# A change to a kernel

A Trainium2 kernel in raw Bass. Each change is traced through the code before it is run; then its result is given, and at the end why.

## The inputs

From the reference program:

~~~python
kernel_name = 'mk_rec_standalone_d1_rec_r8_85f9b7'
~~~

The reference program's inputs, by name, type and shape:

~~~text
r_sequence_ids: int32 [2048, 200]
r_retrieved_indices: int32 [2048, 50]
L0_rec_item_embeddings: float32 [12500, 512]
L0_rec_W_rec: float32 [512, 512]
L0_rec_b_rec: float32 [512]
L0_rec_gate_W: float32 [512, 1024]
L0_rec_gate_b: float32 [512]
L0_rec_proj_W: float32 [12500, 512]
L0_rec_proj_b: float32 [12500]
~~~

## The kernel

This version passes the check below. Parts that the changes do not touch are left out, as marked.

~~~python
from collections import deque
from contextlib import ExitStack
import concourse.bass as bass
from concourse import mybir
F32 = mybir.dt.float32
F16 = mybir.dt.float16
I32 = mybir.dt.int32
U8 = mybir.dt.uint8
ALU = mybir.AluOpType
ACT = mybir.ActivationFunctionType
AX = mybir.AxisListType
P = 128
G = 512
KH = 4
H = 512
QUAD = 4
UNIT = 8
RING = 6
STAGE = 3
CVT = 3
SLOT = 2
GROUPS = 7
LANES = 2
LANE = 4
SUMMED = 4
NORM = 14
NORM_CHUNKS = 7
ROWS = 4
ROW_SLOTS = 3
BANKS = 5
COUNT_BANKS = 3
ABSENT = 512.0
F16_TOP = 14
EXP_BIAS = 127
USER, TURN, GATE = range(3)
FIRST_TURN = [(kind, m) for kind in (TURN, USER, GATE) for m in range(KH)]
FIRST_USER = [(kind, m) for kind in (USER, TURN, GATE) for m in range(KH)]
ORDER = {0: FIRST_TURN, 1: FIRST_TURN, 2: FIRST_USER, 3: FIRST_USER}
PASS = {
    0: dict(pool=10, pieces=(8, 9, 10, 11, 12, 13, 14, 15, 21, 22, 23, 24), square=16, sum=17, high=18, low=19,
            mix=26, fsum=28, flow=29),
    1: dict(pool=32, pieces=(33, 33, 34, 34, 35, 35, 36, 36, 42, 43, 44, 45), square=37, sum=38, high=39, low=40,
            mix=46, fsum=48, flow=48),
}
LOGITS = {
    2: dict(pool=96, pieces=(100, 102, 104, 106, 112, 113, 114, 115, 124, 126, 128, 130), square=117, sum=119, high=120,
            low=122, mix=132, fsum=137, flow=139),
    3: dict(pool=150, pieces=(152, 154, 156, 158, 256, 257, 258, 259, 268, 270, 272, 274), square=261, sum=263, high=264,
            low=266, mix=276, fsum=281, flow=283),
}
WEIGHTS = dict(square=(3, 4), sum=5, high=(6, 7), low=(6, 7))
ADDS_PASS = (0, 26, 52, 126)
class Plan:
    def __init__(self, seq_len, top_k, users, items, hidden):
        self.seq_len, self.top_k = seq_len, top_k
        self.users, self.items, self.hidden = users, items, hidden
        self.low_seq = seq_len - P
        self.chunks = -(-items // P)
        self.pairs = self.chunks // 2
        self.groups = users // G
        self.blocks = users // P
        self.quads = G // QUAD
        self.units = G // UNIT
        self.width = next(n for n in range(512, 0, -1) if items % n == 0)
        self.strips = items // self.width
        self.rounds = top_k // SLOT
        self.copies = 32
        assert self.chunks == 2 * self.pairs == NORM * NORM_CHUNKS and hidden == H
        assert self.groups == 4 and self.rounds * SLOT == top_k
        assert self.items + self.copies - 1 <= self.chunks * P
        self.place_batches()
    def quads_by(self, i, half=1):
        return max(0, min(self.quads, (2 * i + half - 5) * self.quads // 90))
    def units_by(self, i):
        return min(self.units, self.quads_by(i + 1) // 2 + 1)
    def place_batches(self):
# ... lines 77 to 80 left out
        lane = LANE // SLOT
        free = deque((group, None) for group in range(LANES * lane, GROUPS))
        free += [(group, ("lane", 1)) for group in range(lane, LANES * lane)]
        free.append((GROUPS, ("low",)))
        late = deque()
        uses = [0] * (GROUPS + 4)
        done = 0
        for batch in self.batches:
            while not free:
                b, r = self.adds[done]
                group = self.group_of[b, r]
                if group == GROUPS and done >= ADDS_PASS[3]:
                    self.mid_until = done + 1
                else:
                    free.append((group, ("add", done)))
                if done == ADDS_PASS[2] + 4:
# ... lines 97 to 109 left out
def pooling_program(nc, pl, ids, ret_ids, emb, w_rec_t, b_rec, w_gate_t, b_gate, proj_t, proj_b,
                    emb_parts, pool_dram, ret_dram, out):
    NQ, NP, NG, NB, K = pl.chunks, pl.pairs, pl.groups, pl.blocks, pl.top_k
    NS, W = pl.strips, pl.width
    GROUP_BLOCKS = G // P
    TURNS = 3 * NS
    STEPS = [(t, j) for t in range(TURNS) for j in range(2 * GROUP_BLOCKS if t < NS else GROUP_BLOCKS)]
    LAST = len(STEPS)
    def ended(t):
        return sum(1 for turn, j in STEPS if turn <= t)
    def group_of_step(t, j):
        return j // GROUP_BLOCKS if t < NS else t // NS + 1
    with ExitStack() as scope:
        def sem(name):
            return scope.enter_context(nc.semaphore(name))
        def sb(name, shape, dt):
            return scope.enter_context(nc.sbuf_tensor(name, shape, dt))
# ... lines 127 to 146 left out
        fused_unscale = sb("fused_unscale", [P, NG], F32)
# ... lines 148 to 150 left out
        out_scale = sb("out_scale", [P, 2, 2], F32)
        def part_of(tile, at, bytes_, dt):
            return tile[:, at:at + bytes_].bitcast(dt)
# ... lines 154 to 198 left out
        SW = KH * W
# ... lines 200 to 216 left out
        pooled_ps = scope.enter_context(nc.psum_tensor("pooled_ps", [P, KH, 512], F32))
        count_ps = scope.enter_context(nc.psum_tensor("count_ps", [P, COUNT_BANKS, 512], F32))
        spare_ps = scope.enter_context(nc.psum_tensor("spare_ps", [P, 512], F32))
# ... lines 220 to 289 left out
        def wait_pair(eng, p):
            g, i = divmod(p, NP)
            if i == NP - 1:
                eng.wait_ge(pooled_done, KH * (g + 1))
            else:
                eng.wait_ge(pair_pooled, g * (NP - 1) + i + 1)
        def ring_loads(p):
            return sum(1 for q in range(NP, p + 1) if q % RING == p % RING)
        def wait_ret_stored(eng, block):
            if block < SUMMED:
                eng.wait_ge(lane_stored[block], 16)
            else:
                eng.wait_ge(ret_stored[block % 2], 16 * ((block - SUMMED) // 2 + 1))
        def lane_landed(block, a):
            turns = 1 if block < LANES else block - LANES + 2
            return 16 * turns * len(range(a, K, LANE))
        def adds_by_pass(g, i):
            if g <= 0:
                return 0
            return ADDS_PASS[g - 1] + min(ADDS_PASS[g] - ADDS_PASS[g - 1], (i + 1) * (ADDS_PASS[g] - ADDS_PASS[g - 1]) // 47)
        def adds_by_block(n):
            return min(len(pl.adds), ADDS_PASS[NG - 1] + max(0, n - 3) * 2 // 3)
# ... lines 312 to 316 left out
        def _(sp):
            def load_ids(g):
                if g > 0:
                    sp.wait_ge(ids_ready, g)
                sp.dma_start(raw, ids[:, g]).then_inc(ids_in, 16)
            def load_stage(i):
                sp.dma_start(stage[:, i % STAGE], table[:, 2 * i:2 * i + 2]).then_inc(stage_in[i % STAGE], 16)
            def store_parts(i):
                sp.wait_ge(low_made, i + 1)
                sp.dma_start(parts[:, 2 * i:2 * i + 2], ring_v[:, i % RING]).then_inc(ring_stored[i % RING], 16)
            def load_parts(p):
                i = p % NP
                wait_pair(sp, p - RING)
                if p - RING < NP:
                    sp.wait_ge(ring_stored[p % RING], 16 * ((p - RING) // RING + 1))
                sp.wait_ge(ring_stored[i % RING], 16 * (i // RING + 1))
                sp.dma_start(ring_v[:, p % RING], parts[:, 2 * i:2 * i + 2]).then_inc(ring_in[p % RING], 16)
            def store_pool(g):
                sp.wait_ge(pooled_moved, KH * (g + 1))
                sp.dma_start(pool_dram[g], pool_out).then_inc(pool_stored, 16)
            def load_pool(g):
                sp.wait_ge(pool_stored, 16 * (g + 1))
                if g > 0:
                    sp.wait_ge(fused_low, g)
                else:
                    sp.wait_ge(weight_low, 2)
                sp.dma_start(pool_t, pool_dram[g]).then_inc(pool_in, 16)
            def load_strip(t):
                c = t % NS
                if t >= 2:
                    sp.wait_ge(strip_low, t - 1)
                sp.dma_start(strip[:, t % 2], proj[:, :, c * W:(c + 1) * W]).then_inc(strip_in[t % 2], 16)
            def load_bias(t):
                c = t % NS
                if t >= 2:
                    sp.wait_ge(logits_moved, ended(t - 2))
                sp.dma_start(bias[:, t % 2], proj_b.rearrange("(a n) -> a n", a=1)[:, c * W:(c + 1) * W]
                             .broadcast_to((P, W))).then_inc(bias_in[t % 2], 16)
# ... lines 355 to 366 left out
                if i >= STAGE:
                    store_parts(i - STAGE)
                load_stage(i)
                if i == 20:
                    load_ids(2)
            for i in range(NP - STAGE, NP):
                store_parts(i)
            for g in range(1, NG):
                for i in range(NP):
                    load_parts(g * NP + i)
                    if i == 12:
                        store_pool(g - 1)
                    if i == 20 and g == 1:
                        load_ids(3)
                    if g == NG - 1:
                        if i == 4:
                            sp.wait_ge(cvt_made, (NG - 1) * NP)
                            sp.dma_start(raw_rec, w_rec_t.rearrange("(k p) n -> p k n", p=P)).then_inc(rec_in, 16)
                            sp.dma_start(raw_gate, w_gate_t.rearrange("(k p) n -> p k n", p=P)).then_inc(gate_in, 16)
                        if i == 14:
                            load_pool(0)
                        if i == 35:
                            load_pool(1)
                        if i == 34:
                            sp.wait_ge(cvt_made, (NG - 1) * NP + strip_pairs)
                            load_strip(0)
                            load_strip(1)
            sp.wait_ge(cvt_made, (NG - 1) * NP + bias_pairs)
            load_bias(0)
            load_pool(2)
            store_pool(NG - 1)
            for t in range(TURNS):
                if t + 2 < TURNS:
                    load_strip(t + 2)
                if t == 18:
                    load_pool(3)
                if t + 1 < TURNS:
                    load_bias(t + 1)
        @block0.gpsimd
        def _(pool):
            source = emb.rearrange("p (c h) -> (p c) h", h=H)
            def column(block, n):
                return bass.IndirectOffsetOnAxis(ret_rows[:, block * K + n:block * K + n + 1], 0)
            def gather_batch(block, r):
                group = pl.group_of[block, r]
                event = pl.freed_by[block, r]
                if event is not None:
                    kind = event[0]
                    if kind == "low":
                        pool.wait_ge(low_made, NP)
                    elif kind == "cvt":
                        pool.wait_ge(cvt_made, NG * NP)
                    elif kind in ("ret", "lane"):
                        wait_ret_stored(pool, event[1])
                    else:
                        pool.wait_ge(added, event[1] + 1)
                for a in range(SLOT):
                    pool.indirect_dma_start(slots[group][:, a], None, source, column(block, r * SLOT + a))\
                        .then_inc(gather_in[group], 16)
            def store_ret(block):
                pool.wait_ge(ret_made, block - SUMMED + 1)
                pool.dma_start(ret_dram[:, block], slots[pl.group_of[block, 0]][:, 0]).then_inc(ret_stored[block % 2], 16)
            def store_lane(block):
                pool.wait_ge(lane_made, block + 1)
                pool.dma_start(ret_dram[:, block], gathered[:, block % LANES * LANE if block < LANES else 0])\
                    .then_inc(lane_stored[block], 16)
            def gather_lane(block, turn):
                lane = block if block < LANES else 0
                for n in range(turn * LANE, min(turn * LANE + LANE, K)):
                    a = n % LANE
                    to, landed = gathered[:, lane * LANE + a], sum_in[lane][a]
                    if turn == 0:
                        pool.indirect_dma_start(to, None, source, column(block, n)).then_inc(landed, 16)
                    else:
                        pool.wait_ge(landed, lane_landed(block, a) - 16 * len(range(a, K, LANE)) + 16 * turn)
                        pool.indirect_dma_start(to, None, source, column(block, n), compute_op=ALU.add).then_inc(landed, 16)
            pool.iota(columns_i, [[1, P]], base=0, channel_multiplier=0)
            pool.iota(last_row_i, [[0, 1]], base=0, channel_multiplier=1)
# ... lines 445 to 459 left out
            def load_ret(g):
                assert stored >= 4 * g + 4
                for block in range(4 * g, 4 * g + 4):
                    wait_ret_stored(pool, block)
                if g == 0:
                    pool.wait_ge(quad_counted, NG * pl.quads)
                else:
                    pool.wait_ge(gate_used, g)
                pool.dma_start(ret_raw, ret_dram[:, 4 * g:4 * g + 4]).then_inc(raw_in, 16)
# ... lines 469 to 503 left out
        def _(dve):
            def prepare_ids(g):
                dve.drain()
                dve.wait_ge(ids_in, 16 * (g + 1))
                dve.tensor_scalar(chunk_of, raw, -1.0, None, ALU.add)
                dve.tensor_scalar(chunk_key, raw, 0.0, ABSENT, ALU.is_equal, ALU.mult)
                if g > 0:
                    dve.wait_ge(present_counted, g)
                dve.tensor_scalar(present[:], raw, 0.0, None, ALU.not_equal)
                dve.drain()
                dve.tensor_scalar(clamped, chunk_of, 0.0, float(pl.items - 1), ALU.max, ALU.min)
                dve.drain()
                dve.tensor_scalar(raw, clamped, P - 1, None, ALU.bitwise_and)
                dve.tensor_scalar(clamped, clamped, 7, None, ALU.logical_shift_right)
                dve.drain()
                dve.tensor_tensor(row_key, raw, chunk_key, ALU.add)
# ... lines 520 to 522 left out
            def make_hots(n):
                u = n % pl.units
                if n >= 2:
                    dve.wait_ge(quad_counted, 2 * (n - 1))
                rk = row_key[:, u * 16:u * 16 + 16].rearrange("p (k a v) -> p k a v", a=1, v=2)
                ck = chunk_key[:, u * 16:u * 16 + 16].rearrange("p (k a v) -> p k a v", a=1, v=2)
                cols = pair_columns[:].rearrange("p (a c) v -> p a c v", a=1)
                dve.tensor_tensor(row_hots[:, n % 2], cols.broadcast_to((P, 8, P, 2)),
                                  rk.broadcast_to((P, 8, P, 2)), ALU.is_equal)
                dve.tensor_tensor(chunk_hots[:, n % 2], cols[:, :, 0:NQ].broadcast_to((P, 8, NQ, 2)),
                                  ck.broadcast_to((P, 8, NQ, 2)), ALU.is_equal).then_inc(hots_made, 1)
            def split_low(i):
                dve.wait_ge(high_made, i + 1)
                dve.scalar_tensor_tensor(ring_v[:, i % RING, :, 1, :], stage[:, i % STAGE], small[:, 1:2],
                                         ring_v[:, i % RING, :, 0, :], ALU.mult, ALU.subtract).then_inc(low_made, 1)
            def make_recip(g):
                dve.wait_ge(present_counted, g + 1)
                dve.drain()
                dve.tensor_scalar(recip[:], spare_ps[:], 1.0, None, ALU.max)
                dve.drain()
                dve.reciprocal(recip[:], recip[:])
                dve.drain()
                dve.tensor_scalar(recip[:], recip[:], small[:, 2:3], None, ALU.mult)
                dve.drain().then_inc(recip_made, 1)
            def move_pooled(g):
                if g > 0:
                    dve.wait_ge(pool_stored, 16 * g)
                for m in range(KH):
                    dve.wait_ge(pooled_done, KH * g + m + 1)
                    dve.tensor_tensor(pool_out[:, m], pooled_ps[:, m], recip[:], ALU.mult).then_inc(pooled_moved, 1)
            def finish_lane(block):
                at = (block if block < LANES else 0) * LANE
                for a in range(LANE):
                    dve.wait_ge(sum_in[at // LANE][a], lane_landed(block, a))
                dve.tensor_tensor(gathered[:, at:at + 2], gathered[:, at:at + 2], gathered[:, at + 2:at + 4], ALU.add)
                dve.drain()
                dve.tensor_tensor(gathered[:, at], gathered[:, at], gathered[:, at + 1], ALU.add).then_inc(lane_made, 1)
            def add_batch(k):
                block, r = pl.adds[k]
                total, more = pl.group_of[block, 0], pl.group_of[block, r]
                if r == 1:
                    dve.wait_ge(gather_in[total], 16 * SLOT * pl.landed[block, 0])
                dve.wait_ge(gather_in[more], 16 * SLOT * pl.landed[block, r])
                dve.drain()
                dve.tensor_tensor(slots[total], slots[total], slots[more], ALU.add).then_inc(added, 1)
                if r == pl.rounds - 1:
                    dve.drain()
                    dve.tensor_tensor(slots[total][:, 0], slots[total][:, 0], slots[total][:, 1], ALU.add)\
                        .then_inc(ret_made, 1)
            def mix(g):
                dve.wait_ge(dense_moved, 12 * (g + 1))
                dve.drain()
                dve.tensor_tensor(user_t, user_t, ret_t, ALU.subtract)
                dve.drain()
                dve.tensor_tensor(user_t, user_t, gate_t, ALU.mult)
                dve.drain().then_inc(gate_used, 1)
                dve.tensor_tensor(user_t, user_t, ret_t, ALU.add).then_inc(fused_made, 1)
            def scale_fused(g):
                dve.wait_ge(fused_summed, g + 1)
                dve.drain()
                scale_from_squares(dve, spare_ps[:, 4 + g:5 + g], expo[:], fused_scale[:, g:g + 1],
                                   fused_unscale[:, g:g + 1])
                dve.drain().then_inc(fused_scaled, 1)
            def fused_part(g, part):
                return fused[g // 2][:, part, :, (g % 2) * G:(g % 2 + 1) * G]
            def low_fused(g):
                dve.wait_ge(fused_high, g + 1)
                dve.scalar_tensor_tensor(fused_part(g, 1), user_t, fused_scale[:, g:g + 1], fused_part(g, 0),
                                         ALU.mult, ALU.subtract).then_inc(fused_low, 1)
            def scale_strip(c):
                dve.wait_ge(strip_summed, c + 1)
                dve.drain()
                scale_from_squares(dve, spare_ps[:, c % 2:c % 2 + 1], expo[:], strip_scale[:, c:c + 1],
                                   strip_unscale[:, c:c + 1])
                dve.drain().then_inc(strip_scaled, 1)
            def low_strip(t):
                c = t % NS
                dve.wait_ge(strip_high, t + 1)
                dve.scalar_tensor_tensor(strip_parts[:, t % 2, 1], strip[:, t % 2], strip_scale[:, c:c + 1],
                                         strip_parts[:, t % 2, 0], ALU.mult, ALU.subtract).then_inc(strip_low, 1)
            def scale_out(t):
                c = t % NS
                first, last = (0, 2) if t < NS else (t // NS + 1, t // NS + 2)
                dve.drain()
                dve.tensor_scalar(out_scale[:, t % 2, 0:last - first], fused_unscale[:, first:last],
                                  strip_unscale[:, c:c + 1], None, ALU.mult)
            def scale_weights():
                dve.wait_ge(weight_summed, 1)
                for w in range(2):
                    dve.drain()
                    scale_from_squares(dve, spare_ps[:, 8 + w:9 + w], expo[:], weight_scale[:, w:w + 1],
                                       weight_unscale[:, w:w + 1])
                dve.drain()
                dve.tensor_scalar(user_unscale, weight_unscale[:, 0:1], small[:, 2:3], None, ALU.mult)
                dve.drain().then_inc(weight_scaled, 1)
            def low_weight(w):
                raw_w, parts_w = ((raw_rec, w_rec), (raw_gate, w_gate))[w]
                dve.wait_ge(weight_high, w + 1)
                dve.scalar_tensor_tensor(parts_w[:, 1], raw_w, weight_scale[:, w:w + 1], parts_w[:, 0],
                                         ALU.mult, ALU.subtract).then_inc(weight_low, 1)
            def low_pool(g):
                dve.wait_ge(pool_high, g + 1)
                dve.scalar_tensor_tensor(pool_parts[:, 1], pool_t, small[:, 1:2], pool_parts[:, 0],
                                         ALU.mult, ALU.subtract).then_inc(pool_low, 1)
            def scale_both(g):
                dve.wait_ge(both_summed, g + 1)
                dve.drain()
                scale_from_squares(dve, spare_ps[:, 10 + g:11 + g], expo[:], both_scale[:, g:g + 1],
                                   gate_unscale[:, g:g + 1])
                dve.drain()
                dve.tensor_scalar(gate_unscale[:, g:g + 1], gate_unscale[:, g:g + 1], weight_unscale[:, 1:2], None, ALU.mult)
                dve.drain().then_inc(both_scaled, 1)
            def low_both(g):
                dve.wait_ge(both_high, 2 * g + 1)
                dve.scalar_tensor_tensor(user_parts[:, 1], user_t, both_scale[:, g:g + 1], user_parts[:, 0],
                                         ALU.mult, ALU.subtract).then_inc(both_low, 1)
                dve.wait_ge(both_high, 2 * g + 2)
                for half in range(2):
                    at = slice(half * KH // 2, (half + 1) * KH // 2)
                    dve.scalar_tensor_tensor(ret_low[half], ret_t[:, at], both_scale[:, g:g + 1], ret_high[:, at],
                                             ALU.mult, ALU.subtract).then_inc(both_low, 1)
            def dense_step(at, places):
                if places is PASS:
                    if WEIGHTS["sum"] == at:
                        scale_weights()
                    for w in range(2):
                        if WEIGHTS["low"][w] == at:
                            low_weight(w)
                for g, place in places.items():
                    if place["pool"] == at:
                        low_pool(g)
                    if place["sum"] == at:
                        scale_both(g)
                    if place["low"] == at:
                        low_both(g)
                    if place["mix"] == at:
                        mix(g)
                    if place["fsum"] == at:
                        scale_fused(g)
                    if place["flow"] == at:
                        low_fused(g)
            dve.wait_ge(columns_made, 1)
            dve.tensor_copy(pair_columns[:], columns_i.rearrange("p (c a) -> p c a", a=1).broadcast_to((P, P, 2)))
            dve.tensor_scalar(last_row_i, last_row_i, pl.copies - 1, None, ALU.bitwise_and)
            dve.drain()
            dve.tensor_scalar(last_row, last_row_i, float(pl.items - 1), None, ALU.add)
            prepare_ids(0)
            make_hots(0)
            make_hots(1)
            def make_ret_rows(first, last):
                at = slice(first * K, last * K)
                dve.tensor_scalar(wrapped[:, at], ret_rows[:, at], 0.0, float(pl.items), ALU.is_lt, ALU.mult)
                dve.drain()
                dve.tensor_tensor(wrapped[:, at], wrapped[:, at], ret_rows[:, at], ALU.add)
                dve.drain()
                dve.tensor_scalar(ret_rows[:, at], wrapped[:, at], 0.0, last_row, ALU.max, ALU.min)
                dve.drain()
                dve.tensor_scalar(chunk_i[:, at], ret_rows[:, at], 7, None, ALU.logical_shift_right)
                dve.drain()
                dve.tensor_scalar(ret_rows[:, at], ret_rows[:, at], P - 1, None, ALU.bitwise_and)
                dve.drain()
                dve.scalar_tensor_tensor(ret_rows[:, at], ret_rows[:, at], float(NQ), chunk_i[:, at], ALU.mult, ALU.add)
# ... lines 685 to 701 left out
            for g in range(NG):
# ... lines 703 to 706 left out
                for i in range(NP):
# ... lines 708 to 717 left out
                            make_hots((g + 1) * pl.units + made)
                            made += 1
                    if g == 0 and i + 3 < NP:
                        split_low(i + 3)
                    if g == NG - 1 and i > 0:
                        wait_pair(dve, g * NP + i - 1)
                    before = adds_by_pass(g, i - 1) if i > 0 else adds_by_pass(g - 1, NP - 1)
                    for k in range(before, adds_by_pass(g, i)):
                        add_batch(k)
                    if g == NG - 1:
                        dense_step(i, PASS)
                        if i == 36:
                            scale_strip(0)
                        if i == 42:
                            low_strip(0)
                if g + 2 < NG:
                    prepare_ids(g + 2)
                    make_hots((g + 2) * pl.units)
                    make_hots((g + 2) * pl.units + 1)
            move_pooled(NG - 1)
            dve.drain()
            scale_out(0)
            dve.drain()
            for n, (t, j) in enumerate(STEPS):
                r, v = divmod(n, ROWS)
                if v == 0 and r >= ROW_SLOTS:
                    dve.wait_ge(rows_stored[r % ROW_SLOTS], 16 * (r // ROW_SLOTS))
                if j == 0:
                    dve.wait_ge(bias_in[t % 2], 16 * (t // 2 + 1))
                dve.wait_ge(logits_made, n + 1)
                dve.scalar_tensor_tensor(rows[:, r % ROW_SLOTS, v], logit_ps[n % BANKS][:, 0:W],
                                         out_scale[:, t % 2, j // GROUP_BLOCKS:j // GROUP_BLOCKS + 1], bias[:, t % 2],
                                         ALU.mult, ALU.add).then_inc(logits_moved, 1)
                if j == 1 and t + 1 < NS:
                    scale_strip(t + 1)
                if j == (3 if t < NS else 1) and t + 1 < TURNS:
                    low_strip(t + 1)
                    if (t + 1) % NS > 0:
                        scale_out(t + 1)
                        dve.drain()
                for k in range(adds_by_block(n - 1), adds_by_block(n)):
                    add_batch(k)
                dense_step(n, LOGITS)
                if t + 1 in (NS, 2 * NS) and n + 1 == ended(t):
                    dve.drain()
                    scale_out(t + 1)
                    dve.drain()
        @block0.scalar
        def _(act):
            def move_quad(q):
                g, k = divmod(q, pl.quads)
                act.wait_ge(quad_counted, q + 1)
                act.activation(counts_v[:, g % 2, :, k * QUAD:(k + 1) * QUAD],
                               count_ps[:, q % COUNT_BANKS, 0:QUAD * NQ].rearrange("p (u c) -> p c u", u=QUAD),
                               ACT.Copy).then_inc(quad_moved, 1)
            def square_norm(n):
                act.wait_ge(norm_in[n % 3], 16 * (n // 3 + 1))
                act.activation(norm_stage[:, n % 3], norm_stage[:, n % 3], ACT.Square, accum_out=norm[:, n:n + 1])\
                    .then_inc(norm_squared, 1)
            def split_high(i):
                act.wait_ge(stage_in[i % STAGE], 16 * (i // STAGE + 1))
                if i >= RING:
                    wait_pair(act, i - RING)
                    act.wait_ge(ring_stored[i % RING], 16 * (i // RING))
                act.activation(ring_v[:, i % RING, :, 0, :], stage[:, i % STAGE], ACT.Copy, scale=small[:, 1:2])\
                    .then_inc(high_made, 1)
            def widen(p):
                g, i = divmod(p, NP)
                if i == 0:
                    act.wait_ge(quad_moved, (g + 1) * pl.quads)
                if p >= CVT:
                    wait_pair(act, p - CVT)
                act.activation(cvt[:, p % CVT], counts_v[:, g % 2, 2 * i:2 * i + 2], ACT.Copy).then_inc(cvt_made, 1)
            def square_weight(w):
                act.wait_ge((rec_in, gate_in)[w], 16)
                act.activation((w_rec_junk, w_gate_junk)[w], (raw_rec, raw_gate)[w], ACT.Square,
                               accum_out=weight_sq[:, w:w + 1]).then_inc(weight_squared, 1)
            def high_weight(w):
                act.wait_ge(weight_scaled, 1)
                act.activation((w_rec, w_gate)[w][:, 0], (raw_rec, raw_gate)[w], ACT.Copy,
                               scale=weight_scale[:, w:w + 1]).then_inc(weight_high, 1)
            def high_pool(g):
                act.wait_ge(pool_in, 16 * (g + 1))
                if g == 0:
                    act.wait_ge(weight_low, 2)
                act.activation(pool_parts[:, 0], pool_t, ACT.Copy, scale=small[:, 1:2]).then_inc(pool_high, 1)
            def move_dense(g, s):
                z = 12 * g + s
                kind, m = ORDER[g][s]
                source = dense_ps[s % 2]
                act.wait_ge(dense_made, z + 1)
                if kind == USER:
                    if g > 0:
                        act.wait_ge(fused_low, g)
                    else:
                        act.wait_ge(biases_in, 32)
                    act.activation(user_t[:, m], source, ACT.Identity, scale=user_unscale,
                                   bias=b_rec_t[:, m:m + 1]).then_inc(dense_moved, 1)
                elif kind == TURN:
                    if g > 0:
                        act.wait_ge(fused_made, g)
                    else:
                        act.wait_ge(weight_low, 2)
                    act.activation(ret_t[:, m], source, ACT.Copy, scale=1.0 / K).then_inc(dense_moved, 1)
                else:
                    act.activation(gate_t[:, m], source, ACT.Sigmoid, scale=gate_unscale[:, g:g + 1],
                                   bias=b_gate_t[:, m:m + 1]).then_inc(dense_moved, 1)
            def square_both(g):
                act.wait_ge(dense_moved, 12 * g + 8)
                act.activation(user_junk, user_t, ACT.Square, accum_out=both_sq[:, 2 * g:2 * g + 1])
                act.activation(ret_junk, ret_t, ACT.Square, accum_out=both_sq[:, 2 * g + 1:2 * g + 2])\
                    .then_inc(both_squared, 1)
            def high_both(g):
                act.wait_ge(both_scaled, g + 1)
                act.activation(user_parts[:, 0], user_t, ACT.Copy, scale=both_scale[:, g:g + 1]).then_inc(both_high, 1)
                act.activation(ret_high, ret_t, ACT.Copy, scale=both_scale[:, g:g + 1]).then_inc(both_high, 1)
            def square_fused(g):
                act.wait_ge(fused_made, g + 1)
                act.activation(ret_t, user_t, ACT.Square, accum_out=fused_sq[:, g:g + 1]).then_inc(fused_squared, 1)
            def high_fused(g):
                act.wait_ge(fused_scaled, g + 1)
                if g == 0:
                    act.wait_ge(quad_counted, NG * pl.quads)
                    act.wait_ge(present_counted, NG)
                if g == 2:
                    act.wait_ge(pool_stored, 16 * NG)
                    act.wait_ge(added, pl.mid_until)
                act.activation(fused[g // 2][:, 0, :, (g % 2) * G:(g % 2 + 1) * G], user_t, ACT.Copy,
                               scale=fused_scale[:, g:g + 1]).then_inc(fused_high, 1)
            def dense_step(at, places):
                if places is PASS:
                    for w in range(2):
                        if WEIGHTS["square"][w] == at:
                            square_weight(w)
                        if WEIGHTS["high"][w] == at:
                            high_weight(w)
                for g, place in places.items():
                    if place["pool"] == at:
                        high_pool(g)
                    for piece in range(12):
                        if place["pieces"][piece] == at:
                            move_dense(g, piece)
                    if place["square"] == at:
                        square_both(g)
                    if place["high"] == at:
                        high_both(g)
                    if place["mix"] == at:
                        square_fused(g)
                    if place["fsum"] == at:
                        high_fused(g)
            def square_strip(c):
                act.wait_ge(strip_in[c % 2], 16 * (c // 2 + 1))
                if c >= 2:
                    act.wait_ge(logits_made, ended(c - 2))
                act.activation(square_junk[:, c % 2], strip[:, c % 2], ACT.Square, accum_out=strip_sq[:, c:c + 1])\
                    .then_inc(strip_squared, 1)
            def high_strip(t):
                c = t % NS
                act.wait_ge(strip_in[t % 2], 16 * (t // 2 + 1))
                act.wait_ge(strip_scaled, c + 1)
                if t >= 2:
                    act.wait_ge(logits_made, ended(t - 2))
                act.activation(strip_parts[:, t % 2, 0], strip[:, t % 2], ACT.Copy, scale=strip_scale[:, c:c + 1])\
                    .then_inc(strip_high, 1)
            def store_rows(r):
                t, j = STEPS[r * ROWS]
                c = t % NS
                first = group_of_step(t, j) * GROUP_BLOCKS
                act.wait_ge(logits_moved, ROWS * (r + 1))
                act.dma_start(out.rearrange("(b p) i -> p b i", p=P)[:, first:first + ROWS, c * W:(c + 1) * W],
                             rows[:, r % ROW_SLOTS]).then_inc(rows_stored[r % ROW_SLOTS], 16)
            act.wait_ge(columns_made, 1)
# ... lines 890 to 902 left out
            for g in range(NG):
                moved = 0
                for i in range(NP):
# ... lines 906 to 908 left out
                    if g + 1 < NG:
# ... lines 910 to 914 left out
                        if i == NP - 1:
                            widen(p + 1)
                            widen(p + 2)
                    else:
                        dense_step(i, PASS)
                        if i == 34:
# ... lines 921 to 924 left out
            for n, (t, j) in enumerate(STEPS):
                if j == 0 and t + 1 < NS:
                    square_strip(t + 1)
                dense_step(n, LOGITS)
                if j == (2 if t < NS else 0) and t + 1 < TURNS:
                    high_strip(t + 1)
                if n >= ROWS + 2 and n % ROWS == 2:
# ... lines 932 to 936 left out
        def _(pe):
            def count_present(g):
                pe.wait_ge(ids_ready, g + 1)
                if g > 0:
                    pe.wait_ge(recip_made, g)
                asked = present[:].rearrange("p (k t v) -> p k t v", t=2, v=2)
                for part in range(2):
                    last = pe.matmul(spare_ps[:].rearrange("p (k v) -> p k v", v=2), ones_h[:], asked[:, :, part, :],
                                     start=(part == 0), stop=(part == 1))
                last.then_inc(present_counted, 1)
            def count_quad(q):
                pe.wait_ge(hots_made, q // 2 + 1)
# ... lines 949 to 951 left out
                for u in range(QUAD):
                    pair, v = divmod(q % 2 * QUAD + u, 2)
                    to = count_ps[:, q % COUNT_BANKS, u * NQ:(u + 1) * NQ]
                    for part in range(2):
                        last = pe.matmul(to, row_hots[:, slot, pair * 2 + part, :, v],
                                         chunk_hots[:, slot, pair * 2 + part, :, v],
                                         start=(part == 0), stop=(part == 1))
                last.then_inc(quad_counted, 1)
            def pool_half(g, i, half):
                p = g * NP + i
                if half == 0:
                    pe.wait_ge(cvt_made, p + 1)
                    if g == 0:
                        pe.wait_ge(low_made, i + 1)
                    else:
                        pe.wait_ge(ring_in[p % RING], 16 * ring_loads(p))
                for m in range(half * KH // 2, (half + 1) * KH // 2):
                    if i == 0 and g > 0:
                        pe.wait_ge(pooled_moved, KH * (g - 1) + m + 1)
                    for c in range(2):
                        for part in range(2):
                            last = pe.matmul(pooled_ps[:, m], ring_v[:, p % RING, c, part, m * P:(m + 1) * P],
                                             cvt[:, p % CVT, c], start=(i == 0 and c == 0 and part == 0),
                                             stop=(i == NP - 1 and c == 1 and part == 1))
                    if i == NP - 1:
                        last.then_inc(pooled_done, 1)
                if i < NP - 1 and half == 1:
                    last.then_inc(pair_pooled, 1)
            def split_products(to, weights, high, low, m, first, last):
                for k in range(KH):
                    for at, (w, x) in enumerate(((0, high[k]), (0, low[k]), (1, high[k]))):
                        done = pe.matmul(to, weights[:, w, k, m * P:(m + 1) * P], x,
                                         start=(first and k == 0 and at == 0), stop=(last and k == KH - 1 and at == 2))
                return done
            def dense_piece(g, s):
                z = 12 * g + s
                kind, m = ORDER[g][s]
                to = dense_ps[s % 2]
                if z >= 2:
                    pe.wait_ge(dense_moved, z - 1)
                if kind == USER:
                    pe.wait_ge(weight_low, 2)
                    pe.wait_ge(pool_low, g + 1)
                    high, low = ([pool_parts[:, t, k] for k in range(KH)] for t in range(2))
                    last = split_products(to, w_rec, high, low, m, True, True)
                elif kind == TURN:
                    pe.wait_ge(raw_in, 16 * (g + 1))
                    for b in range(4):
                        last = pe.transpose(to[:, b * P:(b + 1) * P], ret_raw[:, b, m * P:(m + 1) * P], identity[:])
                else:
                    pe.wait_ge(both_low, 3 * g + 3)
                    high, low = ([user_parts[:, t, k] for k in range(KH)] for t in range(2))
                    split_products(to, w_gate[:, :, 0:KH], high, low, m, True, False)
                    high, low = [ret_high[:, k] for k in range(KH)], [ret_low[k // 2][:, k % 2] for k in range(KH)]
                    last = split_products(to, w_gate[:, :, KH:2 * KH], high, low, m, False, True)
                last.then_inc(dense_made, 1)
            sums_made = {"weight": 0, "both": 0, "fused": 0, "strip": 0}
            def wait_sums_read(kind):
                pe.wait_ge(recip_made, NG)
                if sums_made["weight"] > 0:
                    pe.wait_ge(weight_scaled, sums_made["weight"])
                if sums_made["both"] > 0:
                    pe.wait_ge(both_scaled, sums_made["both"])
                if sums_made["fused"] > 0:
                    pe.wait_ge(fused_scaled, sums_made["fused"])
                if sums_made["strip"] > 0:
                    pe.wait_ge(strip_scaled, sums_made["strip"])
                sums_made[kind] += 1
            def sum_weights():
                wait_sums_read("weight")
                pe.wait_ge(weight_squared, 2)
                pe.matmul(spare_ps[:, 8:10], ones_f[:], weight_sq, start=True, stop=True).then_inc(weight_summed, 1)
            def sum_both(g):
                wait_sums_read("both")
                pe.wait_ge(both_squared, g + 1)
                pe.matmul(spare_ps[:, 10 + g:11 + g], ones_f[:], both_sq[:, 2 * g:2 * g + 1], start=True, stop=False)
                pe.matmul(spare_ps[:, 10 + g:11 + g], ones_f[:], both_sq[:, 2 * g + 1:2 * g + 2], start=False, stop=True)\
                    .then_inc(both_summed, 1)
            def sum_fused(g):
                wait_sums_read("fused")
                pe.wait_ge(fused_squared, g + 1)
                pe.matmul(spare_ps[:, 4 + g:5 + g], ones_f[:], fused_sq[:, g:g + 1], start=True, stop=True)\
                    .then_inc(fused_summed, 1)
            def dense_step(at, places):
                if places is PASS and WEIGHTS["sum"] == at:
                    sum_weights()
                for g, place in places.items():
                    for piece in range(12):
                        if place["pieces"][piece] == at:
                            dense_piece(g, piece)
                    if place["sum"] == at:
                        sum_both(g)
                    if place["fsum"] == at:
                        sum_fused(g)
            def sum_strip(c):
                wait_sums_read("strip")
                pe.wait_ge(strip_squared, c + 1)
                pe.matmul(spare_ps[:, c % 2:c % 2 + 1], ones_f[:], strip_sq[:, c:c + 1], start=True, stop=True)\
                    .then_inc(strip_summed, 1)
            def make_logits(n):
                t, j = STEPS[n]
                g = group_of_step(t, j)
                if j == 0:
                    pe.wait_ge(strip_low, t + 1)
                if j % GROUP_BLOCKS == 0:
                    pe.wait_ge(fused_low, g + 1)
                if n == 0:
                    pe.wait_ge(pooled_moved, KH * NG)
                if n >= BANKS:
                    pe.wait_ge(logits_moved, n - BANKS + 1)
                at_user = (g % 2 * GROUP_BLOCKS + j % GROUP_BLOCKS) * P
                for k in range(KH):
                    for at, (f, w) in enumerate(((0, 0), (0, 1), (1, 0))):
                        last = pe.matmul(logit_ps[n % BANKS][:, 0:W], fused[g // 2][:, f, k, at_user:at_user + P],
                                         strip_parts[:, t % 2, w, k, :],
                                         start=(k == 0 and at == 0), stop=(k == KH - 1 and at == 2))
                last.then_inc(logits_made, 1)
            pe.wait_ge(consts_made, 1)
            count_present(0)
# ... lines 1071 to 1092 left out
            for n, (t, j) in enumerate(STEPS):
                make_logits(n)
                if j == 1 and t + 1 < NS:
                    sum_strip(t + 1)
                dense_step(n, LOGITS)
def scale_from_squares(dve, squares, expo, scale, unscale):
    dve.tensor_scalar(expo, squares.bitcast(I32), 23, None, ALU.logical_shift_right)
    dve.drain()
    dve.tensor_scalar(expo, expo, float(EXP_BIAS + 2), None, ALU.add)
    dve.drain()
    dve.tensor_scalar(expo, expo, 1, None, ALU.logical_shift_right)
    dve.drain()
    dve.tensor_scalar(expo, expo, -1.0, float(2 * EXP_BIAS + F16_TOP + 1), ALU.mult, ALU.add)
    dve.drain()
    dve.tensor_scalar(expo, expo, float(2 * EXP_BIAS - 1), None, ALU.min)
    dve.drain()
    dve.tensor_scalar(scale.bitcast(I32), expo, 23, None, ALU.logical_shift_left)
    dve.drain()
    dve.tensor_scalar(expo, expo, -1.0, float(2 * EXP_BIAS), ALU.mult, ALU.add)
    dve.drain()
    dve.tensor_scalar(unscale.bitcast(I32), expo, 23, None, ALU.logical_shift_left)
def kernel(r_sequence_ids, r_retrieved_indices, L0_rec_item_embeddings, L0_rec_W_rec, L0_rec_b_rec,
           L0_rec_gate_W, L0_rec_gate_b, L0_rec_proj_W, L0_rec_proj_b):
# ... lines 1116 to 1125 left out
    ids[:pl.low_seq, 1] = seq.T[P:]
    ids = np.ascontiguousarray(ids.reshape(P, 2, pl.groups, G // 2, 2).transpose(0, 2, 3, 1, 4)).reshape(P, pl.groups, 2 * G)
    ret_ids = np.ascontiguousarray(ret.reshape(pl.blocks, P, -1).transpose(1, 0, 2)).reshape(P, -1)
    emb = np.empty((pl.chunks * P, hidden), table.dtype)
# ... lines 1130 to 1139 left out
    args = [nc.dram_tensor(name, a.shape, mybir.dt.from_np(a.dtype), kind="ExternalInput").ap()
            for name, a in arrays.items()]
    emb_parts = nc.dram_tensor("emb_parts", (P, pl.chunks * 2 * hidden), F16, kind="Internal").ap()
    pool_dram = nc.dram_tensor("pool_dram", (pl.groups, P, KH, G), F32, kind="Internal").ap()
    ret_dram = nc.dram_tensor("ret_dram", (P, pl.blocks, hidden), F32, kind="Internal").ap()
    out = nc.dram_tensor("logits", (users, items), F32, kind="ExternalOutput").ap()
# ... lines 1146 to 1149 left out
~~~

## The check

Each version is built for the chip and then run in the instruction-level simulator with its race detector on. The run must end, and the outputs must be finite and agree with the reference within bounds. A version can fail by a data race, a semaphore race, a deadlock, NaN or inf, wrong values, a read of memory that it has not written, or a refusal by the build. The simulator fills memory that was never written with NaN and refuses most reads of bytes that still belong to an earlier tile.

## Change 1, to the kernel above

~~~diff
--- before.py
+++ after.py
@@ -37,12 +37,13 @@
 FIRST_USER = [(kind, m) for kind in (USER, TURN, GATE) for m in range(KH)]
 ORDER = {0: FIRST_TURN, 1: FIRST_TURN, 2: FIRST_USER, 3: FIRST_USER}
 PASS = {
-    0: dict(pool=10, pieces=(8, 9, 10, 11, 12, 13, 14, 15, 21, 22, 23, 24), square=16, sum=17, high=18, low=19,
-            mix=26, fsum=28, flow=29),
-    1: dict(pool=32, pieces=(33, 33, 34, 34, 35, 35, 36, 36, 42, 43, 44, 45), square=37, sum=38, high=39, low=40,
-            mix=46, fsum=48, flow=48),
+    0: dict(pool=10, pieces=(8, 9, 10, 11, 12, 13, 14, 15, 22, 23, 24, 25), square=16, sum=17, high=19, low=20,
+            mix=27, fsum=29, flow=30),
+    1: dict(pool=33, pieces=(33, 33, 34, 34, 35, 35, 36, 36, 42, 43, 44, 45), square=37, sum=38, high=40, low=40,
+            mix=46),
 }
 LOGITS = {
+    1: dict(fsum=0, flow=1),
     2: dict(pool=96, pieces=(100, 102, 104, 106, 112, 113, 114, 115, 124, 126, 128, 130), square=117, sum=119, high=120,
             low=122, mix=132, fsum=137, flow=139),
     3: dict(pool=150, pieces=(152, 154, 156, 158, 256, 257, 258, 259, 268, 270, 272, 274), square=261, sum=263, high=264,
@@ -385,7 +386,7 @@
                             sp.dma_start(raw_gate, w_gate_t.rearrange("(k p) n -> p k n", p=P)).then_inc(gate_in, 16)
                         if i == 14:
                             load_pool(0)
-                        if i == 35:
+                        if i == 36:
                             load_pool(1)
                         if i == 34:
                             sp.wait_ge(cvt_made, (NG - 1) * NP + strip_pairs)
@@ -649,17 +650,17 @@
                         if WEIGHTS["low"][w] == at:
                             low_weight(w)
                 for g, place in places.items():
-                    if place["pool"] == at:
+                    if place.get("pool") == at:
                         low_pool(g)
-                    if place["sum"] == at:
+                    if place.get("sum") == at:
                         scale_both(g)
-                    if place["low"] == at:
+                    if place.get("low") == at:
                         low_both(g)
-                    if place["mix"] == at:
+                    if place.get("mix") == at:
                         mix(g)
-                    if place["fsum"] == at:
+                    if place.get("fsum") == at:
                         scale_fused(g)
-                    if place["flow"] == at:
+                    if place.get("flow") == at:
                         low_fused(g)
             dve.wait_ge(columns_made, 1)
             dve.tensor_copy(pair_columns[:], columns_i.rearrange("p (c a) -> p c a", a=1).broadcast_to((P, P, 2)))
@@ -852,18 +853,18 @@
                         if WEIGHTS["high"][w] == at:
                             high_weight(w)
                 for g, place in places.items():
-                    if place["pool"] == at:
+                    if place.get("pool") == at:
                         high_pool(g)
                     for piece in range(12):
-                        if place["pieces"][piece] == at:
+                        if "pieces" in place and place["pieces"][piece] == at:
                             move_dense(g, piece)
-                    if place["square"] == at:
+                    if place.get("square") == at:
                         square_both(g)
-                    if place["high"] == at:
+                    if place.get("high") == at:
                         high_both(g)
-                    if place["mix"] == at:
+                    if place.get("mix") == at:
                         square_fused(g)
-                    if place["fsum"] == at:
+                    if place.get("fsum") == at:
                         high_fused(g)
             def square_strip(c):
                 act.wait_ge(strip_in[c % 2], 16 * (c // 2 + 1))
@@ -1037,11 +1038,11 @@
                     sum_weights()
                 for g, place in places.items():
                     for piece in range(12):
-                        if place["pieces"][piece] == at:
+                        if "pieces" in place and place["pieces"][piece] == at:
                             dense_piece(g, piece)
-                    if place["sum"] == at:
+                    if place.get("sum") == at:
                         sum_both(g)
-                    if place["fsum"] == at:
+                    if place.get("fsum") == at:
                         sum_fused(g)
             def sum_strip(c):
                 wait_sums_read("strip")
~~~

### Trace

1. Hunks in order.
 - PASS/LOGITS tables: group 0's gate pieces go to 22-25, high 19, low 20, mix 27, fsum 29, flow 30. Group 1's pool goes to 33 and high to 40, and its `fsum`/`flow` leave PASS (48) for LOGITS steps 0 and 1. Touched, among others: `pool_t`, `user_t`, `fused[0]`, `fused_scale`, `fused_unscale`, `spare_ps`, and the semaphores `fused_squared`, `fused_summed`, `fused_scaled`, `fused_high`, `fused_low`.
 - SP: `load_pool(1)` moves from i 35 to i 36.
 - Three `dense_step` functions (DVE, ACT, PE): subscripts become `.get`, or a `"pieces" in place` test.

2. The `.get` form. LOGITS[1] has only fsum=0 and flow=1, so `place.get("pool")` is None, and `None == 0` is false at step 0. `place.get("fsum") == at` is `0 == 0`, true. PASS[1] without fsum gives None. Nothing fires twice. DVE, ACT and PE all iterate the same tables, so the fused calls remain paired.

3. Group 0 in the last pass (NP = 98/2 = 49, i from 0 to 48). Does the shift break a chain? PE runs `sum_both(0)` at 17 and DVE `scale_both(0)` at 17. ACT `high_both(0)` at 19 waits `both_scaled` 1, and DVE `low_both(0)` at 20 waits `both_high` 1 and 2. PE's gate pieces at 22 wait `both_low` 3. ACT moves pieces up to 25, and DVE `mix(0)` at 27 waits `dense_moved` 12. ACT `square_fused(0)` at 27 waits `fused_made` 1, PE sums at 29, DVE scales at 29, ACT writes high at 29, and DVE low at 30 waits `fused_high` 1. Each wait refers to an earlier or equal position, so this closes.

4. `load_pool(1)` at i = 36. SP has by then issued load_parts for pair 36, which waited pair 30. It then waits `fused_low` 1, made by DVE at i = 30, where DVE needs only pair 29. ACT `high_pool(1)` at 33 waits `pool_in` 32. SP must also pass `load_strip(0)` at i = 34, which waits `cvt_made` for `strip_pairs`; that value and the last-pass widen lines are left out. The ACT stall has moved one i later, while the SP order strip-before-pool is the same, so the printed change does not tighten that wait. PE's USER pieces at 35 and 36 wait `pool_low` 2, from DVE at 33. TURN pieces at 33 wait `raw_in` 32, whose load waits `gate_used` 1 from mix(0) at 27. No cycle appears.

5. Group 1's later part. `high_both(1)` at 40 and `low_both(1)` at 40 precede gate pieces at 42. `mix(1)` and `square_fused(1)` run at 46, giving `fused_squared` 2.

6. LOGITS step 0, can it hang? PE `make_logits(0)` needs `fused_low` 1, `strip_low` 1 and `pooled_moved` 16. Then `sum_fused(1)` waits `fused_scaled` 1, `strip_scaled` 1 and `fused_squared` 2, all earlier. DVE waits `logits_made` 1, moves block 0, and `scale_fused(1)` waits `fused_summed` 2. ACT runs `square_strip(1)` and then `high_fused(1)` waiting `fused_scaled` 2. At step 1 PE's `sum_strip(1)` waits `fused_scaled` 2, which protects `spare_ps` from being written under DVE's read. DVE `scale_strip(1)` then `low_fused(1)` waits `fused_high` 2. PE at j = 4 waits `fused_low` 2. No hang.

7. SP after the last pass: `load_bias(0)`, `load_pool(2)`, `store_pool(NG - 1)`. `load_pool(2)` now blocks until DVE step 1 (`fused_low` 2). Does DVE need anything behind it? bias 0 is issued before, strips 0 and 1 were loaded at i = 34, and `move_pooled(3)` waits `pool_stored` 48, whose last store was at i = 12. `pool_stored` 64 is asked only by `high_fused` for g == 2. `adds_by_block(0)` and `adds_by_block(1)` are both min(len, 126), so step 1 adds no new batch wait beyond what was reached. This closes as no deadlock.

8. Memory of `fused[0]`. ACT writes group 1 at columns G:2G while PE reads group 0 at 0:G in steps 0-3. The slices are disjoint, and PE reads the upper half only after `fused_low` 2. No race there.

9. Who else consumes what `scale_fused(1)` writes? It produces `fused_scale[:, 1:2]` and `fused_unscale[:, 1:2]`. The scale is read by high and low, both ordered after. The unscale is read by `scale_out`. Before the STEPS loop DVE executes `move_pooled(NG - 1)`, `dve.drain()`, `scale_out(0)`. With t = 0 < NS, `first, last = (0, 2)`, so the instruction reads `fused_unscale[:, 0:2]` into `out_scale[:, 0, 0:2]`. Formerly `scale_fused(1)` ran at i = 48, before this point. Now it runs inside step n = 0, after it. Both are on DVE in program order, so the read always comes first.

10. Does some earlier write fill column 1? `fused_unscale` is its own tensor, `sb("fused_unscale", [P, NG], F32)`, not a view of another. The printed writer is `scale_from_squares` from `scale_fused(g)`, and by then only g = 0 has run. No printed line initialises column 1; the setup lines that are left out are not relied on. The fill is therefore NaN, and NaN times `strip_unscale[:, 0]` is NaN.

11. Is `out_scale[:, 0, 1]` recomputed before use? At t = 0, j = 3 DVE calls `scale_out(1)`, which writes slot 1 % 2 = 1. Slot 0 is next written by `scale_out(2)` at t = 1, j = 3. Steps t = 0, j = 4..7 use `out_scale[:, 0, 1:2]` in the `scale_out`-scaled `scalar_tensor_tensor` into `rows`, and `store_rows` sends those to `out`. So 512 users of group 1 in the first strip get NaN. Even a finite stale value there would give wrong logits.

12. Weighing. Waits, PSUM bank sharing and the SP order hold in the printed lines. The premature `scale_out(0)` is certain on every schedule, since one in-order queue fixes it. The root is a read of a never-written column. The simulator's NaN fill makes it show as NaN in `out_scale` and then in the logits, so NaN is forecast ahead of a refused read.

Verdict before the run: it produces NaN or inf (chance of passing: 4 in 100).

### Result

The version read memory that it had not written, or went out of bounds.

~~~text
RuntimeError: Attempt to read data for sbuf tensor fused_unscale (id: 26) accessed memory that's partially uninitialized
~~~

## Trying a fix

Step 9 named this read: `fused_unscale` is partially uninitialized because `scale_out(0)` takes columns 0:2 after only `scale_fused(0)` ran. Column 1 must wait for `scale_fused(1)` in step 0; column 0 is needed at once, so the multiplication is split around it.

~~~diff
--- before.py
+++ after.py
@@ -738,5 +738,5 @@
             move_pooled(NG - 1)
             dve.drain()
-            scale_out(0)
+            dve.tensor_scalar(out_scale[:, 0, 0:1], fused_unscale[:, 0:1], strip_unscale[:, 0:1], None, ALU.mult)
             dve.drain()
             for n, (t, j) in enumerate(STEPS):
@@ -760,4 +760,7 @@
                     add_batch(k)
                 dense_step(n, LOGITS)
+                if n == 0:
+                    scale_out(0)
+                    dve.drain()
                 if t + 1 in (NS, 2 * NS) and n + 1 == ended(t):
                     dve.drain()
~~~

Step 0 reads only `out_scale[:, 0, 0:1]`. After `dense_step(0, LOGITS)` both columns of `fused_unscale` are written, and `scale_out(0)` fills slot 0 between two drains, before steps 4 to 7 read column 1. Column 0 is rewritten with the same value. No wait, semaphore or tensor is added. The remaining risk is a second fault hidden by this one, such as an overlap in left-out allocations, and it looks small. Chance of passing: 88 in 100.

The patched version passed the check.

The run confirms that the patch cures the fault in the simulator; the patched version was not run on a chip. `fsum=0` and `flow=1` stay in LOGITS, so no part of the change is given up. It costs a second multiplication of column 0 and two more drains in step 0. The code shows another place: `scale_out(0)` could follow any of steps 1 to 3 instead, since j = 4 first uses column 1.

## Why change 1 failed

The deciding rule, that most reads, this one among them, must follow the write of every byte they take, comes from the check. Before the change, `fsum=48` in PASS kept it: `scale_fused(1)` then stood ahead of `scale_out(0)` on the same queue.

By the code a chip would be harmed too (not run): group 1's 512 users would get the first strip scaled from whatever column 1 held when it was read.

The trace in hindsight. The cause was right, but the form was not: step 12 said "NaN is forecast ahead of a refused read", and the simulator refused the read itself. Step 10's "The fill is therefore NaN" led there; the NaN product never arose, because the refusal came first. Steps 9 and 11 decided the case and hold, except that the logits that step 11 says "get NaN" were never made, for the same reason. The result settles step 10's doubt: no left-out line fills column 1 before that read. Step 4 rested partly on the left-out widen lines and `strip_pairs`; the patched version keeps the moved places and passes, which supports its reading in the simulator. Step 7 is wrong that `pool_stored` 64 is asked only by `high_fused` for g == 2: `load_pool(3)` waits for `16 * (g + 1)` = 64 too, but it stands behind `store_pool(NG - 1)` on the same queue, at t = 18, so the step's conclusion holds.

To carry over. When a step that writes a value is moved later, list every reader of each of its outputs, including one that reads several groups' columns at once before the loop, and check that each still comes after the write.
